# A change to a kernel

A Trainium2 kernel in Tile. Each change is traced through the code before it is run; then its result is given, and at the end why.

## The inputs

From the reference program:

~~~python
kernel_name = 'mk_adj_resnorm_d2_adj_512_022de6'
def setup_inputs(seed: int = 0):
    np.random.seed(seed)
    _w = jnp.asarray
    def _rec_inputs():
        import jax
        import jax.numpy as jnp
        _gk = jax.random.key(seed)
        x = -0.0002928 + 1 * jax.random.normal(jax.random.fold_in(_gk, 1), (32, 512, 512), jnp.float32)
        _w = (1.0 + jnp.arange(512, dtype=jnp.float32)) ** -0.5
        _w = _w / _w.mean()
        _pij = jnp.clip(0.03125 * _w[:, None] * _w[None, :], 0.0, 1.0)
        _a = jax.random.uniform(jax.random.fold_in(_gk, 2), (512, 512)) < _pij
        _a = jnp.logical_or(_a, jnp.eye(512, dtype=bool))
        _af = _a.astype(jnp.float32)
        adj = _af
        return x, adj
    x, adj = _rec_inputs()
    def _L0_gnn_setup():
        import jax, jax.numpy as jnp
        import numpy as np
        B, N, D = (4, 2048, 512)
        H, HD = (8, 64)
        key = jax.random.key(seed)
        ks = jax.random.split(key, 6)
        x = jax.random.normal(ks[0], (B, N, D), dtype=jnp.float32)
        adj = (jax.random.uniform(ks[1], (N, N)) < 0.1).astype(jnp.float32)
        adj = jnp.maximum(adj, jnp.eye(N, dtype=jnp.float32))
        s = 0.02
        Wq = jax.random.normal(ks[2], (D, H * HD), dtype=jnp.float32) * s
        Wk = jax.random.normal(ks[3], (D, H * HD), dtype=jnp.float32) * s
        Wv = jax.random.normal(ks[4], (D, H * HD), dtype=jnp.float32) * s
        bq = jnp.zeros((H * HD,), dtype=jnp.float32)
        bk = jnp.zeros((H * HD,), dtype=jnp.float32)
        bv = jnp.zeros((H * HD,), dtype=jnp.float32)
        return {'x': x, 'adj': adj, 'Wq': Wq, 'bq': bq, 'Wk': Wk, 'bk': bk, 'Wv': Wv, 'bv': bv}
    _L0_gnn_all = _L0_gnn_setup()
    _L0_gnn_in = {k: v for k, v in _L0_gnn_all.items() if k in ('Wq', 'bq', 'Wk', 'bk', 'Wv', 'bv', )}
    del _L0_gnn_all
    def _L1_gnn_setup():
        import jax, jax.numpy as jnp
        import numpy as np
        B, N, F_IN, F_OUT = (16, 2048, 512, 512)
        key = jax.random.key(seed)
        k1, k2, k3 = jax.random.split(key, 3)
        x = jax.random.normal(k1, (B, N, F_IN), dtype=jnp.float32)
        adj = jax.random.uniform(k2, (N, N), dtype=jnp.float32)
        bound = np.sqrt(6.0 / F_OUT)
        weight = jax.random.uniform(k3, (F_IN, F_OUT), dtype=jnp.float32, minval=-bound, maxval=bound)
        bias = jnp.zeros((F_OUT,), dtype=jnp.float32)
        return {'x': x, 'adj': adj, 'weight': weight, 'bias': bias}
    _L1_gnn_all = _L1_gnn_setup()
    _L1_gnn_in = {k: v for k, v in _L1_gnn_all.items() if k in ('weight', 'bias', )}
    del _L1_gnn_all
    return {
        "x": x,
        "adj": adj,
        "L0_gnn_Wq": _L0_gnn_in["Wq"],
        "L0_gnn_bq": _L0_gnn_in["bq"],
        "L0_gnn_Wk": _L0_gnn_in["Wk"],
        "L0_gnn_bk": _L0_gnn_in["bk"],
        "L0_gnn_Wv": _L0_gnn_in["Wv"],
        "L0_gnn_bv": _L0_gnn_in["bv"],
        "L1_gnn_weight": _L1_gnn_in["weight"],
        "L1_gnn_bias": _L1_gnn_in["bias"],
    }
~~~

## The kernel

This version passes the check below.

~~~python
from contextlib import ExitStack
import concourse.bass as bass
import concourse.tile as tile
from concourse import mybir
from concourse.bass import ts
from concourse.masks import make_identity
from concourse._compat import with_exitstack
F32 = mybir.dt.float32
I32 = mybir.dt.int32
F32R = mybir.dt.float32r
AF = mybir.ActivationFunctionType
ALU = mybir.AluOpType
AX = mybir.AxisListType
P = 128
H = 8
HD = 64
EPS = 1e-5
MASKED = -1e9
TINY = 1.1754943508222875e-38
CUT = 60.0
INV_LOW, INV_HIGH = 1e-25, 1e25
@with_exitstack
def unshifted(
    ctx: ExitStack,
    tc: tile.TileContext,
    x: bass.AP,
    adj: bass.AP,
    Wq: bass.AP,
    bq: bass.AP,
    Wk: bass.AP,
    bk: bass.AP,
    Wv: bass.AP,
    bv: bass.AP,
    W1: bass.AP,
    b1: bass.AP,
    out: bass.AP,
):
    nc = tc.nc
    B, N, D = x.shape
    NT = N // P
    DT = D // P
    G = H // 2
    SCALE = 1.0 / HD**0.5
    consts = ctx.enter_context(tc.tile_pool(name="consts", bufs=1))
    acts = ctx.enter_context(tc.tile_pool(name="acts", bufs=2))
    work = ctx.enter_context(tc.tile_pool(name="work", bufs=2))
    small = ctx.enter_context(tc.tile_pool(name="small", bufs=3))
    ps_mm = ctx.enter_context(tc.tile_pool(name="ps_mm", bufs=2, space=bass.MemoryType.PSUM))
    ps_sc = ctx.enter_context(tc.tile_pool(name="ps_sc", bufs=2, space=bass.MemoryType.PSUM))
    ps_sm = ctx.enter_context(tc.tile_pool(name="ps_sm", bufs=1, space=bass.MemoryType.PSUM))
    ps_av = ctx.enter_context(tc.tile_pool(name="ps_av", bufs=1, space=bass.MemoryType.PSUM))
    X = {}
    def load_x(b):
        X[b] = acts.tile([P, 16, DT, 32], F32, name="x", bufs=1)
        for q in range(4):
            nc.sync.dma_start(
                X[b][32 * q : 32 * (q + 1)],
                x[b][:, ts(q, P)].rearrange("(k s) (t r) -> s k t r", s=32, r=32),
            )
    XR = {}
    def load_residual(b):
        XR[b] = acts.tile([P, NT, D], F32, name="xr", bufs=1)
        nc.sync.dma_start(XR[b], x[b].rearrange("(t p) d -> p t d", p=P))
    def load_blocked(w, name, engine):
        t = consts.tile([P, DT, w.shape[1]], F32, name=name)
        for q in range(4):
            engine.dma_start(t[32 * q : 32 * (q + 1)], w[ts(q, P), :].rearrange("(t r) o -> r t o", r=32))
        return t
    def load_weight(w, name, pool=consts):
        t = pool.tile([P, DT, w.shape[1]], F32, name=name)
        nc.sync.dma_start(t, w.rearrange("(t p) o -> p t o", p=P))
        return t
    def load_row(v, name):
        t = consts.tile([P, v.shape[0]], F32, name=name)
        nc.sync.dma_start(t, bass.AP(tensor=v.tensor, offset=v.offset, ap=[[0, P], [1, v.shape[0]]]))
        return t
    def load_column(v, name):
        t = consts.tile([P, DT], F32, name=name)
        nc.sync.dma_start(t, v.rearrange("(t p) -> p t", p=P))
        return t
    load_x(0)
    wv = load_blocked(Wv, "wv", nc.scalar)
    bv_r = load_row(bv, "bv_r")
    bk_c = load_column(bk, "bk_c")
    bq_c = load_column(bq, "bq_c")
    wk = load_blocked(Wk, "wk", nc.sync)
    wq = load_blocked(Wq, "wq", nc.scalar)
    adj_sb = acts.tile([P, NT, N], F32, name="xr", bufs=1)
    nc.sync.dma_start(adj_sb, adj.rearrange("(t p) o -> p t o", p=P))
    w1 = load_weight(W1, "w1")
    b1_r = load_row(b1, "b1_r")
    if B > 1:
        load_x(1)
    ident = consts.tile([P, P], F32, name="ident")
    make_identity(nc, ident)
    minus_half = consts.tile([P, NT], F32, name="minus_half")
    nc.gpsimd.memset(minus_half, -0.5)
    sel = consts.tile([P, 2, 32], F32, name="sel")
    nc.gpsimd.memset(sel, 0.0)
    for c in range(2):
        nc.gpsimd.memset(sel[:, c, c : c + 1], 1.0)
    bq_s = consts.tile([P, DT], F32, name="bq_s")
    nc.vector.tensor_scalar(bq_s, bq_c, SCALE, None, op0=ALU.mult)
    INV = consts.tile([P, B, NT, H], F32, name="inv")
    maskT = consts.tile([P, NT, N], F32, name="maskT")
    adjT = consts.tile([P, NT, N], F32R, name="adjT")
    dis = consts.tile([P, NT], F32, name="dis")
    lost = consts.tile([P, NT], F32, name="lost")
    def adjacency():
        for m in range(NT):
            p = ps_mm.tile([P, N], F32, name="mm")
            for n in range(NT):
                nc.tensor.transpose(p[:, ts(n, P)], adj_sb[:, n, ts(m, P)], ident)
            nc.vector.tensor_scalar(maskT[:, m, :], p, 0.0, MASKED, op0=ALU.is_equal, op1=ALU.mult)
            nc.vector.tensor_copy(adjT[:, m, :], p)
            off = work.tile([P, N], F32, name="off", tag="e", bufs=3)
            nc.vector.tensor_tensor(off, p, adjT[:, m, :], ALU.not_equal)
            nc.vector.tensor_reduce(lost[:, m : m + 1], off, AX.X, ALU.add)
        deg = consts.tile([P, NT], F32, name="deg")
        nc.vector.tensor_reduce(deg, adj_sb, AX.X, ALU.add)
        pos = consts.tile([P, NT], F32, name="pos")
        nc.vector.tensor_scalar(pos, deg, 0.0, None, op0=ALU.is_gt)
        safe = consts.tile([P, NT], F32, name="safe")
        nc.vector.tensor_scalar(safe, deg, TINY, None, op0=ALU.max)
        root = consts.tile([P, NT], F32, name="root")
        nc.gpsimd.tensor_tensor(root, safe, minus_half, ALU.pow)
        nc.vector.tensor_mul(dis, root, pos)
    QT, KT, V = {}, {}, {}
    def project(b):
        xb = X[b]
        xT = acts.tile([P, DT, N], F32, name="xT", tag="T", bufs=2)
        def turn(d):
            nc.vector.transpose(xT[:, d, :].rearrange("p (k s) -> p k s", s=32), xb[:, :, d, :])
        def heads(w, bias, scale, to, name, o):
            to[b, o] = acts.tile([P, N], F32, name=name, bufs=5)
            p = ps_mm.tile([P, N], F32, name="mm")
            for d in range(DT):
                nc.tensor.matmul(p, w[:, d, ts(o, P)], xT[:, d, :], start=d == 0, stop=d == DT - 1)
            nc.scalar.activation(to[b, o], p, AF.Identity, bias=bias[:, o : o + 1], scale=scale)
        def value(n):
            if n == 0:
                V[b] = acts.tile([P, NT, D], F32, name="v")
            p = ps_mm.tile([P, D], F32, name="mm")
            for d in range(DT):
                nc.tensor.matmul(p, xT[:, d, ts(n, P)], wv[:, d, :], start=d == 0, stop=d == DT - 1)
            nc.vector.tensor_add(V[b][:, n, :], p, bv_r)
        pieces = [(0.01, turn, (d,)) for d in range(DT)]
        pieces += [(4, value, (n,)) for n in range(NT)]
        for o in range(DT):
            pieces.append((4, heads, (wk, bk_c, 1.0, KT, "kT", o)))
            pieces.append((4, heads, (wq, bq_s, SCALE, QT, "qT", o)))
        return pieces
    E, ACC, AV, SM, YT, X1, HI, LO = {}, {}, {}, {}, {}, {}, {}, {}
    def scores(s):
        b, g, jj = s
        E[s] = work.tile([P, 2, 2, N], F32, name="e", bufs=3)
        for l in range(2):
            j = 2 * jj + l
            e = E[s][:, l]
            p = ps_sc.tile([P, 2, N], F32, name="sc")
            for k in range(2):
                r = slice(k * HD, (k + 1) * HD)
                nc.tensor.matmul(p[:, k, :], KT[b, g][r, ts(j, P)], QT[b, g][r, :], start=True, stop=True)
            nc.vector.scalar_tensor_tensor(
                e, p, CUT, maskT[:, j, None, :].to_broadcast([P, 2, N]), op0=ALU.min, op1=ALU.add
            )
            nc.scalar.activation(e, e, AF.Exp)
        if jj == 0:
            ACC[b, g] = work.tile([P, 2, N], F32, name="acc", bufs=3)
            nc.gpsimd.tensor_add(ACC[b, g], E[s][:, 0], E[s][:, 1])
        else:
            for l in range(2):
                nc.gpsimd.tensor_add(ACC[b, g], ACC[b, g], E[s][:, l])
    def values(s):
        b, g, jj = s
        e = E.pop(s)
        if jj == 0:
            AV[b, g] = ps_av.tile([P, N], F32, name="av")
        av = AV[b, g]
        for l in range(2):
            j = 2 * jj + l
            for k in range(2):
                nc.tensor.matmul(
                    av[k * HD : (k + 1) * HD, :], V[b][:, j, ts(2 * g + k, HD)], e[:, l, k, :],
                    start=j == 0, stop=j == NT - 1,
                )
        if jj == 0:
            return
        yb = work.tile([P, 4, NT, 32], F32, name="yb", bufs=2)
        nc.vector.transpose(
            yb.rearrange("p l i s -> p i l s"), av.rearrange("p (i r l) -> p i l r", i=NT, l=4)
        )
        if g == 0:
            YT[b] = acts.tile([P, 2 * H, NT, 32], F32, name="yT", bufs=1)
        for q in range(4):
            nc.sync.dma_start(
                YT[b][:, 4 * g + q].rearrange("p i s -> p (i s)"),
                yb[32 * q : 32 * (q + 1)].rearrange("r l i s -> r l (i s)"),
            )
    def sums(b, c):
        if c == 0:
            SM[b] = ps_sm.tile([P, N], F32, name="sm")
        for q in range(4):
            nc.tensor.matmul(
                SM[b][32 * q : 32 * (q + 1), :], sel[:, c, :], ACC[b, 2 * c + q // 2][:, q % 2, :],
                start=c == 0, stop=c == 1,
            )
    def layer_norm(to, y):
        st = small.tile([P, 6], F32, name="st")
        nc.vector.bn_stats(st, y)
        mv = small.tile([P, 2], F32, name="mv")
        nc.vector.bn_aggr(mv, st)
        ve = small.tile([P, 1], F32, name="ve")
        nc.vector.tensor_scalar(ve, mv[:, 1:2], EPS, None, op0=ALU.add)
        rstd = small.tile([P, 1], F32, name="rstd")
        nc.gpsimd.tensor_tensor(rstd, ve, minus_half[:, 0:1], ALU.pow)
        nc.vector.tensor_scalar(to, y, mv[:, 0:1], rstd, op0=ALU.subtract, op1=ALU.mult)
    def finish(b):
        def inverse():
            sT = work.tile([P, N], F32, name="sT", bufs=1)
            nc.vector.tensor_scalar(sT, SM.pop(b), 1e-36, None, op0=ALU.max)
            p = ps_mm.tile([P, NT, 4, 32], F32, name="mm")
            for i in range(NT):
                nc.tensor.transpose(p[:, i].rearrange("p q r -> p (q r)"), sT[:, ts(i, P)], ident)
            for c in range(2):
                nc.vector.reciprocal(INV[:, b, :, 4 * c : 4 * (c + 1)], p[:, :, :, c])
        def norm(i):
            if i == 0:
                X1[b] = acts.tile([P, NT, D], F32, name="x1", bufs=1)
                HI[b] = acts.tile([P, NT, D], F32R, name="hi", bufs=1)
                LO[b] = acts.tile([P, NT, D], F32R, name="lo", bufs=1)
            y = work.tile([P, D], F32, name="y")
            nc.vector.tensor_mul(
                y.rearrange("p (h c s) -> p h c s", h=H, s=32),
                YT[b][:, :, i, :].rearrange("p (h c) s -> p h c s", h=H),
                INV[:, b, i, :, None, None].to_broadcast([P, H, 2, 32]),
            )
            nc.gpsimd.tensor_add(y, y, XR[b][:, i, :])
            x1 = X1[b][:, i, :]
            layer_norm(x1, y)
            d = dis[:, i : i + 1]
            nc.scalar.activation(HI[b][:, i, :], x1, AF.Copy, scale=d)
            nc.vector.scalar_tensor_tensor(LO[b][:, i, :], x1, d, HI[b][:, i, :], op0=ALU.mult, op1=ALU.subtract)
            nc.gpsimd.tensor_add(x1, x1, b1_r)
        return [(1, inverse, ())] + [(0.01, norm, (i,)) for i in range(NT)]
    def convolve(b):
        Z = {}
        def first(d):
            if d == 0:
                Z[0] = acts.tile([P, DT, N], F32, name="zT", tag="T", bufs=2)
            p = ps_mm.tile([P, N], F32, name="mm")
            for m in range(NT):
                nc.tensor.matmul(p, HI[b][:, m, ts(d, P)], adjT[:, m, :], start=m == 0, stop=False)
                nc.tensor.matmul(p, LO[b][:, m, ts(d, P)], adjT[:, m, :], start=False, stop=m == NT - 1)
            nc.scalar.copy(Z[0][:, d, :], p)
        def second(n):
            p = ps_mm.tile([P, D], F32, name="mm")
            for d in range(DT):
                nc.tensor.matmul(p, Z[0][:, d, ts(n, P)], w1[:, d, :], start=d == 0, stop=d == DT - 1)
            y = work.tile([P, D], F32, name="y")
            nc.vector.scalar_tensor_tensor(
                y, p, dis[:, n : n + 1], X1[b][:, n, :], op0=ALU.mult, op1=ALU.add
            )
            ob = work.tile([P, D], F32, name="ob")
            layer_norm(ob, y)
            nc.sync.dma_start(out[b, ts(n, P), :], ob)
        return [(2, first, (d,)) for d in range(DT)] + [(4, second, (n,)) for n in range(NT)]
    def run(pieces, share=1.0):
        due = share * sum(c for c, _, _ in pieces)
        done = 0
        while pieces and done < due:
            c, f, args = pieces.pop(0)
            f(*args)
            done += c
    steps = [(b, g, jj) for b in range(B) for g in range(G) for jj in range(2)]
    S = len(steps)
    PER = 2 * G
    run(project(0))
    adjacency()
    side = []
    for k in range(S + 2):
        b, at = divmod(k, PER)
        if at == 0 and b and b <= B:
            load_residual(b - 1)
        if at == 2:
            run(side)
            ahead = project(b + 1) if b + 1 < B else []
            early = DT + NT + 4
            side = ahead[:early]
            if b:
                side = finish(b - 1) + side + convolve(b - 1)
            side = side + ahead[early:]
            if b + 2 < B:
                load_x(b + 2)
        if k < S:
            scores(steps[k])
        if 1 <= k <= S:
            values(steps[k - 1])
        if k >= 2:
            pb, pg, pj = steps[k - 2]
            if pj == 1 and pg % 2:
                sums(pb, pg // 2)
        run(side, 1.0 / (PER - (at - 2) % PER))
    run(side)
    for f in (finish, convolve):
        run(f(B - 1))
    inv = INV.rearrange("p b i h -> p (b i h)")
    low = work.tile([P, B * NT * H], F32, name="low", tag="e", bufs=3)
    nc.vector.tensor_scalar(low, inv, INV_LOW, None, op0=ALU.is_gt)
    fine = work.tile([P, B * NT * H], F32, name="fine", tag="e", bufs=3)
    nc.vector.tensor_scalar(fine, inv, INV_HIGH, None, op0=ALU.is_lt)
    nc.vector.tensor_mul(fine, fine, low)
    count = small.tile([P, 1], F32, name="count")
    nc.vector.tensor_reduce(count, fine, AX.X, ALU.add)
    more = small.tile([P, 1], F32, name="more")
    nc.vector.tensor_reduce(more, lost, AX.X, ALU.add)
    nc.vector.tensor_sub(count, count, more)
    ones = small.tile([P, 1], F32, name="ones")
    nc.vector.memset(ones, 1.0)
    p = ps_mm.tile([1, 1], F32, name="mm")
    nc.tensor.matmul(p, count, ones, start=True, stop=True)
    bad = small.tile([1, 1], I32, name="bad")
    nc.vector.tensor_scalar(bad, p, -1.0, float(P * B * NT * H), op0=ALU.mult, op1=ALU.add)
    return nc.values_load(bad, min_val=0, max_val=P * B * NT * H + N * N)
@with_exitstack
def general(
    ctx: ExitStack,
    tc: tile.TileContext,
    x: bass.AP,
    adj: bass.AP,
    Wq: bass.AP,
    bq: bass.AP,
    Wk: bass.AP,
    bk: bass.AP,
    Wv: bass.AP,
    bv: bass.AP,
    W1: bass.AP,
    b1: bass.AP,
    out: bass.AP,
):
    nc = tc.nc
    B, N, D = x.shape
    NT = N // P
    DT = D // P
    SCALE = 1.0 / HD**0.5
    consts = ctx.enter_context(tc.tile_pool(name="consts", bufs=1))
    acts = ctx.enter_context(tc.tile_pool(name="acts", bufs=2))
    work = ctx.enter_context(tc.tile_pool(name="work", bufs=3))
    small = ctx.enter_context(tc.tile_pool(name="small", bufs=4))
    ps_mm = ctx.enter_context(tc.tile_pool(name="ps_mm", bufs=2, space=bass.MemoryType.PSUM))
    ps_sc = ctx.enter_context(tc.tile_pool(name="ps_sc", bufs=2, space=bass.MemoryType.PSUM))
    ps_tr = ctx.enter_context(tc.tile_pool(name="ps_tr", bufs=2, space=bass.MemoryType.PSUM))
    ps_av = ctx.enter_context(tc.tile_pool(name="ps_av", bufs=2, space=bass.MemoryType.PSUM))
    X = {}
    def load_x(b):
        X[b] = acts.tile([P, NT, D], F32, name="x")
        nc.sync.dma_start(X[b], x[b].rearrange("(t p) d -> p t d", p=P))
    def load_weight(w, name, pool=consts):
        t = pool.tile([P, DT, w.shape[1]], F32, name=name)
        nc.sync.dma_start(t, w.rearrange("(t p) o -> p t o", p=P))
        return t
    def load_row(v, name):
        t = consts.tile([P, v.shape[0]], F32, name=name)
        nc.sync.dma_start(t, bass.AP(tensor=v.tensor, offset=v.offset, ap=[[0, P], [1, v.shape[0]]]))
        return t
    def load_column(v, name):
        t = consts.tile([P, DT], F32, name=name)
        nc.sync.dma_start(t, v.rearrange("(t p) -> p t", p=P))
        return t
    load_x(0)
    wq = load_weight(Wq, "wq")
    wk = load_weight(Wk, "wk")
    bk_c = load_column(bk, "bk_c")
    bq_c = load_column(bq, "bq_c")
    wv = load_weight(Wv, "wv")
    bv_r = load_row(bv, "bv_r")
    adj_sb = load_weight(adj, "ob", acts)
    w1 = load_weight(W1, "w1")
    b1_r = load_row(b1, "b1_r")
    ident = consts.tile([P, P], F32, name="ident")
    make_identity(nc, ident)
    minus_half = consts.tile([P, NT], F32, name="minus_half")
    nc.gpsimd.memset(minus_half, -0.5)
    bq_s = consts.tile([P, DT], F32, name="bq_s")
    nc.vector.tensor_scalar(bq_s, bq_c, SCALE, None, op0=ALU.mult)
    mask = consts.tile([P, NT, N], F32, name="mask")
    nc.vector.tensor_scalar(mask, adj_sb, 0.0, MASKED, op0=ALU.is_equal, op1=ALU.mult)
    naT = consts.tile([P, NT, N], F32, name="naT")
    def norm_adj():
        deg = consts.tile([P, NT], F32, name="deg")
        nc.vector.tensor_reduce(deg, adj_sb, AX.X, ALU.add)
        pos = consts.tile([P, NT], F32, name="pos")
        nc.vector.tensor_scalar(pos, deg, 0.0, None, op0=ALU.is_gt)
        safe = consts.tile([P, NT], F32, name="safe")
        nc.vector.tensor_scalar(safe, deg, TINY, None, op0=ALU.max)
        root = consts.tile([P, NT], F32, name="root")
        nc.gpsimd.tensor_tensor(root, safe, minus_half, ALU.pow)
        dis = consts.tile([P, NT], F32, name="dis")
        nc.vector.tensor_mul(dis, root, pos)
        for n in range(NT):
            nc.vector.tensor_scalar(adj_sb[:, n, :], adj_sb[:, n, :], dis[:, n : n + 1], None, op0=ALU.mult)
        for m in range(NT):
            p = ps_mm.tile([P, N], F32, name="mm")
            for n in range(NT):
                nc.tensor.transpose(p[:, ts(n, P)], adj_sb[:, n, ts(m, P)], ident)
            nc.vector.tensor_scalar(naT[:, m, :], p, dis[:, m : m + 1], None, op0=ALU.mult)
    QT, KT, V = {}, {}, {}
    def project(b):
        xb = X[b]
        xT = acts.tile([P, DT, N], F32, name="xT", bufs=1)
        for d in range(DT):
            p = ps_mm.tile([P, N], F32, name="mm")
            for n in range(NT):
                nc.tensor.transpose(p[:, ts(n, P)], xb[:, n, ts(d, P)], ident)
            nc.scalar.copy(xT[:, d, :], p)
        QT[b] = acts.tile([P, DT, N], F32, name="qT")
        KT[b] = acts.tile([P, DT, N], F32, name="kT")
        V[b] = acts.tile([P, NT, D], F32, name="v")
        for w, bias, scale, to in ((wk, bk_c, 1.0, KT[b]), (wq, bq_s, SCALE, QT[b])):
            for o in range(DT):
                p = ps_mm.tile([P, N], F32, name="mm")
                for d in range(DT):
                    nc.tensor.matmul(p, w[:, d, ts(o, P)], xT[:, d, :], start=d == 0, stop=d == DT - 1)
                nc.scalar.activation(to[:, o, :], p, AF.Identity, bias=bias[:, o : o + 1], scale=scale)
        for n in range(NT):
            p = ps_mm.tile([P, D], F32, name="mm")
            for d in range(DT):
                nc.tensor.matmul(p, xT[:, d, ts(n, P)], wv[:, d, :], start=d == 0, stop=d == DT - 1)
            nc.vector.tensor_add(V[b][:, n, :], p, bv_r)
    E, ET, SUMS, AV, X1 = {}, {}, {}, {}, {}
    def scores(s):
        b, i, h = s
        r = slice((h % 2) * HD, (h % 2 + 1) * HD)
        p = ps_sc.tile([P, N], F32, name="sc")
        nc.tensor.matmul(p, QT[b][r, h // 2, ts(i, P)], KT[b][r, h // 2, :], start=True, stop=True)
        neg = work.tile([P, N], F32, name="neg")
        low = small.tile([P, 1], F32, name="low")
        nc.vector.tensor_tensor_reduce(
            neg, p, mask[:, i, :], scale=-1.0, scalar=3.4028234663852886e38, op0=ALU.add, op1=ALU.min, accum_out=low
        )
        if h == 0:
            SUMS[b, i] = small.tile([P, H], F32, name="sums")
        E[s] = work.tile([P, N], F32, name="e", bufs=4)
        nc.scalar.activation(
            E[s], neg, AF.Exp, bias=low, scale=-1.0, accum_out=SUMS[b, i][:, h : h + 1]
        )
    def turn(s):
        e = E.pop(s)
        p = ps_tr.tile([P, NT, P], F32, name="tr")
        for j in range(NT):
            nc.tensor.transpose(p[:, j, :], e[:, ts(j, P)], ident)
        ET[s] = work.tile([P, NT, P], F32, name="eT")
        if s[2] % 2:
            nc.vector.tensor_copy(ET[s], p)
        else:
            nc.scalar.copy(ET[s], p)
    def layer_norm(to, y):
        st = small.tile([P, 6], F32, name="st")
        nc.vector.bn_stats(st, y)
        mv = small.tile([P, 2], F32, name="mv")
        nc.vector.bn_aggr(mv, st)
        ve = small.tile([P, 1], F32, name="ve")
        nc.vector.tensor_scalar(ve, mv[:, 1:2], EPS, None, op0=ALU.add)
        rstd = small.tile([P, 1], F32, name="rstd")
        nc.gpsimd.tensor_tensor(rstd, ve, minus_half[:, 0:1], ALU.pow)
        nc.vector.tensor_scalar(to, y, mv[:, 0:1], rstd, op0=ALU.subtract, op1=ALU.mult)
    def values(s):
        b, i, h = s
        if h == 0:
            AV[b, i] = ps_av.tile([P, H, HD], F32, name="av")
        av = AV[b, i]
        et = ET.pop(s)
        for j in range(NT):
            nc.tensor.matmul(
                av[:, h, :], et[:, j, :], V[b][:, j, ts(h, HD)], start=j == 0, stop=j == NT - 1
            )
        if h < H - 1:
            return
        inv = small.tile([P, H], F32, name="inv")
        nc.vector.reciprocal(inv, SUMS.pop((b, i)))
        y = work.tile([P, D], F32, name="y")
        nc.vector.tensor_mul(
            y.rearrange("p (h d) -> p h d", h=H), av, inv[:, :, None].to_broadcast([P, H, HD])
        )
        nc.gpsimd.tensor_add(y, y, X[b][:, i, :])
        if i == 0:
            X1[b] = acts.tile([P, NT, D], F32, name="x1")
        layer_norm(X1[b][:, i, :], y)
    def convolve(b):
        x1 = X1.pop(b)
        zT = acts.tile([P, DT, N], F32, name="zT", bufs=1)
        for d in range(DT):
            p = ps_mm.tile([P, N], F32, name="mm")
            for m in range(NT):
                nc.tensor.matmul(p, x1[:, m, ts(d, P)], naT[:, m, :], start=m == 0, stop=m == NT - 1)
            nc.scalar.copy(zT[:, d, :], p)
        ob = acts.tile([P, NT, D], F32, name="ob")
        for n in range(NT):
            xb1 = work.tile([P, D], F32, name="xb1", bufs=2)
            nc.gpsimd.tensor_add(xb1, x1[:, n, :], b1_r)
            p = ps_mm.tile([P, D], F32, name="mm")
            for d in range(DT):
                nc.tensor.matmul(p, zT[:, d, ts(n, P)], w1[:, d, :], start=d == 0, stop=d == DT - 1)
            y = work.tile([P, D], F32, name="y")
            nc.vector.tensor_add(y, p, xb1)
            layer_norm(ob[:, n, :], y)
        nc.sync.dma_start(out[b].rearrange("(t p) d -> p t d", p=P), ob)
    steps = [(b, i, h) for b in range(B) for i in range(NT) for h in range(H)]
    S = len(steps)
    PER = NT * H
    project(0)
    norm_adj()
    for k in range(S + 3):
        if k < S:
            b, at = divmod(k, PER)
            if at == PER // 2 and b + 1 < B:
                project(b + 1)
            scores(steps[k])
        if 2 <= k < S + 2:
            turn(steps[k - 2])
        if k >= 3:
            values(steps[k - 3])
            b, at = divmod(k - 3, PER)
            if at == 0 and b + 1 < B:
                load_x(b + 1)
            if at == 8 and b:
                convolve(b - 1)
    convolve(B - 1)
def kernel_body(tc: tile.TileContext, *args: bass.AP):
    bad = unshifted(tc, *args)
    with tc.If(bad > 0):
        general(tc, *args)
_INS = [
    "x",
    "adj",
    "L0_gnn_Wq",
    "L0_gnn_bq",
    "L0_gnn_Wk",
    "L0_gnn_bk",
    "L0_gnn_Wv",
    "L0_gnn_bv",
    "L1_gnn_weight",
    "L1_gnn_bias",
]
_OUTS = [((32, 512, 512), "float32")]
def kernel(**inputs):
    import numpy as _np
    import concourse.bacc as _bacc
    import concourse.tile as _tile
    from concourse import mybir as _mybir
    from concourse.bass_utils import run_bass_kernel_spmd as _run
    nc = _bacc.Bacc("TRN2", target_bir_lowering=False, num_devices=1)
    arrays, args = {}, []
    for name in _INS:
        a = _np.ascontiguousarray(inputs[name])
        arrays[f"in_{name}_dram"] = a
        args.append(nc.dram_tensor(f"in_{name}_dram", a.shape, _mybir.dt.from_np(a.dtype), kind="ExternalInput").ap())
    for i, (shape, dtype) in enumerate(_OUTS):
        dt = _mybir.dt.from_np(_np.dtype(dtype))
        args.append(nc.dram_tensor(f"out_{i}_dram", shape, dt, kind="ExternalOutput").ap())
    with _tile.TileContext(nc) as tc:
        kernel_body(tc, *args)
    r = _run(nc, [arrays], core_ids=[0])
    got = tuple(r.results[0][f"out_{i}_dram"] for i in range(len(_OUTS)))
    return got[0]
~~~

## The check

Each version is built for the chip and then run in the instruction-level simulator with its race detector on. The run must end, and the outputs must be finite and agree with the reference within bounds. A version can fail by a data race, a semaphore race, a deadlock, NaN or inf, wrong values, a read of memory that it has not written, or a refusal by the build. The simulator fills memory that was never written with NaN and refuses most reads of bytes that still belong to an earlier tile. Tile gives a tile its slot at its first write; tiles of one tag take their slots in the order in which the code first writes them, while other ready work may be reordered; a deadlock over slots is found when the kernel is built. The race detector takes semaphore waits and drains, with what follows from them, as order. Queue order serves between TensorE's matmuls and transposes, except in the row-tile case below; on another engine it does not order a compute instruction's write after an earlier compute instruction's read, whatever the distance. It also counts as data races, when nothing orders them, two engines on one PSUM bank and 32-partition quadrant, reads included; two matmuls from different row tiles of one tiling mode into one bank and quadrant; and two Pool instructions in which different Q7 cores both read or both write the same 16 partitions, the cores being counted from each operand's start partition. A wait on an engine's compute instruction covers its earlier compute instructions. Most reads of SBUF or PSUM bytes last written under another tensor's name are refused, padding included.

## Change 1, to the kernel above

~~~diff
--- before.py
+++ after.py
@@ -101,7 +101,7 @@
         nc.gpsimd.memset(sel[:, c, c : c + 1], 1.0)
     bq_s = consts.tile([P, DT], F32, name="bq_s")
     nc.vector.tensor_scalar(bq_s, bq_c, SCALE, None, op0=ALU.mult)
-    INV = consts.tile([P, B, NT, H], F32, name="inv")
+    FINE = consts.tile([P, B], F32, name="fine")
     maskT = consts.tile([P, NT, N], F32, name="maskT")
     adjT = consts.tile([P, NT, N], F32R, name="adjT")
     dis = consts.tile([P, NT], F32, name="dis")
@@ -144,13 +144,13 @@
             for d in range(DT):
                 nc.tensor.matmul(p, xT[:, d, ts(n, P)], wv[:, d, :], start=d == 0, stop=d == DT - 1)
             nc.vector.tensor_add(V[b][:, n, :], p, bv_r)
-        pieces = [(0.01, turn, (d,)) for d in range(DT)]
+        pieces = [(0, turn, (d,)) for d in range(DT)]
         pieces += [(4, value, (n,)) for n in range(NT)]
         for o in range(DT):
             pieces.append((4, heads, (wk, bk_c, 1.0, KT, "kT", o)))
             pieces.append((4, heads, (wq, bq_s, SCALE, QT, "qT", o)))
         return pieces
-    E, ACC, AV, SM, YT, X1, HI, LO = {}, {}, {}, {}, {}, {}, {}, {}
+    E, ACC, AV, SM, YT, HI, LO = {}, {}, {}, {}, {}, {}, {}
     def scores(s):
         b, g, jj = s
         E[s] = work.tile([P, 2, 2, N], F32, name="e", bufs=3)
@@ -205,46 +205,73 @@
                 SM[b][32 * q : 32 * (q + 1), :], sel[:, c, :], ACC[b, 2 * c + q // 2][:, q % 2, :],
                 start=c == 0, stop=c == 1,
             )
-    def layer_norm(to, y):
+    def statistics(y, mv, ve):
         st = small.tile([P, 6], F32, name="st")
         nc.vector.bn_stats(st, y)
-        mv = small.tile([P, 2], F32, name="mv")
         nc.vector.bn_aggr(mv, st)
-        ve = small.tile([P, 1], F32, name="ve")
         nc.vector.tensor_scalar(ve, mv[:, 1:2], EPS, None, op0=ALU.add)
-        rstd = small.tile([P, 1], F32, name="rstd")
-        nc.gpsimd.tensor_tensor(rstd, ve, minus_half[:, 0:1], ALU.pow)
-        nc.vector.tensor_scalar(to, y, mv[:, 0:1], rstd, op0=ALU.subtract, op1=ALU.mult)
+    def inverse_root(ve):
+        rstd = small.tile([P, ve.shape[1]], F32, name="rstd")
+        nc.gpsimd.tensor_tensor(rstd, ve, minus_half[:, : ve.shape[1]], ALU.pow)
+        return rstd
     def finish(b):
+        t = {}
         def inverse():
             sT = work.tile([P, N], F32, name="sT", bufs=1)
             nc.vector.tensor_scalar(sT, SM.pop(b), 1e-36, None, op0=ALU.max)
             p = ps_mm.tile([P, NT, 4, 32], F32, name="mm")
             for i in range(NT):
                 nc.tensor.transpose(p[:, i].rearrange("p q r -> p (q r)"), sT[:, ts(i, P)], ident)
+            t["inv"] = small.tile([P, NT, H], F32, name="inv")
             for c in range(2):
-                nc.vector.reciprocal(INV[:, b, :, 4 * c : 4 * (c + 1)], p[:, :, :, c])
-        def norm(i):
-            if i == 0:
-                X1[b] = acts.tile([P, NT, D], F32, name="x1", bufs=1)
-                HI[b] = acts.tile([P, NT, D], F32R, name="hi", bufs=1)
-                LO[b] = acts.tile([P, NT, D], F32R, name="lo", bufs=1)
+                nc.vector.reciprocal(t["inv"][:, :, 4 * c : 4 * (c + 1)], p[:, :, :, c])
+        def judge():
+            inv = t["inv"].rearrange("p i h -> p (i h)")
+            low = small.tile([P, NT * H], F32, name="low")
+            nc.vector.tensor_scalar(low, inv, INV_LOW, None, op0=ALU.is_gt)
+            nc.vector.scalar_tensor_tensor(low, inv, INV_HIGH, low, op0=ALU.is_lt, op1=ALU.mult)
+            nc.vector.tensor_reduce(FINE[:, b : b + 1], low, AX.X, ALU.add)
+        def add(i):
             y = work.tile([P, D], F32, name="y")
             nc.vector.tensor_mul(
                 y.rearrange("p (h c s) -> p h c s", h=H, s=32),
                 YT[b][:, :, i, :].rearrange("p (h c) s -> p h c s", h=H),
-                INV[:, b, i, :, None, None].to_broadcast([P, H, 2, 32]),
-            )
-            nc.gpsimd.tensor_add(y, y, XR[b][:, i, :])
-            x1 = X1[b][:, i, :]
-            layer_norm(x1, y)
+                t["inv"][:, i, :, None, None].to_broadcast([P, H, 2, 32]),
+            )
+            nc.gpsimd.tensor_add(XR[b][:, i, :], y, XR[b][:, i, :])
+        def measure(i):
+            if i == 0:
+                t["mv"] = small.tile([P, NT, 2], F32, name="mv1")
+                t["ve"] = small.tile([P, NT], F32, name="ve1")
+            statistics(XR[b][:, i, :], t["mv"][:, i, :], t["ve"][:, i : i + 1])
+        def root():
+            t["rstd"] = inverse_root(t["ve"])
+        def norm(i):
+            if i == 0:
+                HI[b] = acts.tile([P, NT, D], F32R, name="hi", bufs=1)
+                LO[b] = acts.tile([P, NT, D], F32R, name="lo", bufs=1)
+            x1 = XR[b][:, i, :]
+            nc.vector.tensor_scalar(
+                x1, x1, t["mv"][:, i, 0:1], t["rstd"][:, i : i + 1], op0=ALU.subtract, op1=ALU.mult
+            )
             d = dis[:, i : i + 1]
             nc.scalar.activation(HI[b][:, i, :], x1, AF.Copy, scale=d)
             nc.vector.scalar_tensor_tensor(LO[b][:, i, :], x1, d, HI[b][:, i, :], op0=ALU.mult, op1=ALU.subtract)
             nc.gpsimd.tensor_add(x1, x1, b1_r)
-        return [(1, inverse, ())] + [(0.01, norm, (i,)) for i in range(NT)]
+        order = [(1, inverse, ()), (0, add, (0,)), (0, add, (1,)), (0, measure, (0,)), (0, add, (2,))]
+        order += [(0, measure, (1,)), (0, add, (3,)), (0, measure, (2,)), (0, measure, (3,)), (0, root, ())]
+        order += [(0, judge, ())] + [(0, norm, (i,)) for i in range(NT)]
+        return order
+    def weave(side, main):
+        out, done = [], 0
+        for k, piece in enumerate(main):
+            due = len(side) * (k + 1) // len(main)
+            out += side[done:due] + [piece]
+            done = due
+        return out + side[done:]
     def convolve(b):
         Z = {}
+        Y = {}
         def first(d):
             if d == 0:
                 Z[0] = acts.tile([P, DT, N], F32, name="zT", tag="T", bufs=2)
@@ -257,18 +284,28 @@
             p = ps_mm.tile([P, D], F32, name="mm")
             for d in range(DT):
                 nc.tensor.matmul(p, Z[0][:, d, ts(n, P)], w1[:, d, :], start=d == 0, stop=d == DT - 1)
-            y = work.tile([P, D], F32, name="y")
+            y = work.tile([P, D], F32, name="ob", bufs=3)
             nc.vector.scalar_tensor_tensor(
-                y, p, dis[:, n : n + 1], X1[b][:, n, :], op0=ALU.mult, op1=ALU.add
-            )
-            ob = work.tile([P, D], F32, name="ob")
-            layer_norm(ob, y)
-            nc.sync.dma_start(out[b, ts(n, P), :], ob)
-        return [(2, first, (d,)) for d in range(DT)] + [(4, second, (n,)) for n in range(NT)]
+                y, p, dis[:, n : n + 1], XR[b][:, n, :], op0=ALU.mult, op1=ALU.add
+            )
+            mv = small.tile([P, 2], F32, name="mv")
+            ve = small.tile([P, 1], F32, name="ve")
+            statistics(y, mv, ve)
+            Y[n] = y, mv, inverse_root(ve)
+        def store(n):
+            y, mv, rstd = Y.pop(n)
+            nc.vector.tensor_scalar(y, y, mv[:, 0:1], rstd, op0=ALU.subtract, op1=ALU.mult)
+            nc.sync.dma_start(out[b, ts(n, P), :], y)
+        pieces = [(2, first, (d,)) for d in range(DT)]
+        for n in range(NT):
+            pieces.append((4, second, (n,)))
+            if n:
+                pieces.append((0, store, (n - 1,)))
+        return pieces + [(0, store, (NT - 1,))]
     def run(pieces, share=1.0):
         due = share * sum(c for c, _, _ in pieces)
         done = 0
-        while pieces and done < due:
+        while pieces and (done < due or share == 1.0):
             c, f, args = pieces.pop(0)
             f(*args)
             done += c
@@ -277,18 +314,20 @@
     PER = 2 * G
     run(project(0))
     adjacency()
-    side = []
+    side, late = [], []
     for k in range(S + 2):
         b, at = divmod(k, PER)
-        if at == 0 and b and b <= B:
-            load_residual(b - 1)
         if at == 2:
             run(side)
             ahead = project(b + 1) if b + 1 < B else []
             early = DT + NT + 4
             side = ahead[:early]
             if b:
-                side = finish(b - 1) + side + convolve(b - 1)
+                chain = finish(b - 1)
+                if b < B - 1:
+                    side = chain[:1] + weave(chain[1:], side) + convolve(b - 1)
+                else:
+                    side, late = chain, convolve(b - 1)
             side = side + ahead[early:]
             if b + 2 < B:
                 load_x(b + 2)
@@ -301,17 +340,13 @@
             if pj == 1 and pg % 2:
                 sums(pb, pg // 2)
         run(side, 1.0 / (PER - (at - 2) % PER))
+        if at == 1 and b:
+            load_residual(b - 1)
     run(side)
-    for f in (finish, convolve):
-        run(f(B - 1))
-    inv = INV.rearrange("p b i h -> p (b i h)")
-    low = work.tile([P, B * NT * H], F32, name="low", tag="e", bufs=3)
-    nc.vector.tensor_scalar(low, inv, INV_LOW, None, op0=ALU.is_gt)
-    fine = work.tile([P, B * NT * H], F32, name="fine", tag="e", bufs=3)
-    nc.vector.tensor_scalar(fine, inv, INV_HIGH, None, op0=ALU.is_lt)
-    nc.vector.tensor_mul(fine, fine, low)
+    run(weave(finish(B - 1), late))
+    run(convolve(B - 1))
     count = small.tile([P, 1], F32, name="count")
-    nc.vector.tensor_reduce(count, fine, AX.X, ALU.add)
+    nc.vector.tensor_reduce(count, FINE, AX.X, ALU.add)
     more = small.tile([P, 1], F32, name="more")
     nc.vector.tensor_reduce(more, lost, AX.X, ALU.add)
     nc.vector.tensor_sub(count, count, more)
~~~

### Trace

1. Hunks in order.
- `INV` [P,32,4,8] is replaced by `FINE` [P,32] in consts.
- The `turn` cost goes from 0.01 to 0; `X1` is dropped.
- `layer_norm` splits into `statistics` and `inverse_root`; tag `rstd` now holds [P,4] or [P,1].
- `finish`: new small tags `inv`, `low`, `mv1`, `ve1`. `add` and `norm` work in place in `XR[b]` (tag `xr`, `bufs=1`). New `judge`, new `weave`.
- `convolve`: `y` takes tag `ob`, `bufs=3`; `second` reads `XR[b]`; new `store`.
- `run` drains everything when `share == 1.0`.
- Main loop: `load_residual(b - 1)` moves to the end of `at == 1`; for b = B-1, `convolve(b - 1)` goes into `late`.
- Tail: `run(weave(finish(B - 1), late))`, then `convolve(B - 1)`; `count` reduces `FINE`.

2. Constants. B=32, NT=DT=4, G=4, PER=8, S=256, and k runs 0..257. The share is `1.0 / (PER - (at - 2) % PER)`: 1/8 at at=2, 1/2 at at=0, and exactly 1.0 at at=1, since (-1)%8=7.

3. Do zero-cost pieces get left behind? At at=1 the clause `share == 1.0` empties the list. `run(side)` at at=2 has the default share 1.0 as well. A list of only zero-cost pieces with share below 1 has due=0 and is deferred to at=1. Every piece is traced by then.

4. Middle trip, b=1, tag `xr`. At k=9, `load_residual(0)` takes the slot after `adj_sb`, whose readers were all traced in `adjacency()`. At k=10, side = inverse, weave(chain[1:], 12 project pieces), convolve(0), 4 `heads` pieces. The readers of XR[0] are add, measure, norm and `second`, and all are traced by k=17 through the share-1.0 run. `load_residual(1)` follows that run at the end of k=17. In a middle batch the single slot is therefore requested only after its last reader has been traced. At k=1, `and b` is false, so no load happens.

5. `weave` for a middle batch: 14 finish pieces over 12 project pieces, with order kept inside each list. `measure(i)` follows `add(i)`, `root` follows all four measures, and `norm` follows `root`. `mv1`, `ve1` and `rstd` [P,4] are fully written before `norm` reads them. `minus_half[:, :4]` is the whole [P,NT] tile. `inverse` writes `t["inv"]` columns 0:4 and 4:8 before `add` and `judge` read it.

6. Small-pool lifetimes in `convolve`. The order is second0, second1, store0, second2, store1, second3, store2, store3. At most two `ob`, `mv` and `rstd` tiles await a store, against 3 slots. The stage-one `rstd` is last read by `norm(3)`, before `second(0)` in middle batches. Three slots suffice.

7. Operand legality. `judge` uses VectorE on SBUF tiles starting at partition 0. The GpSimd `tensor_add(XR..., y, XR...)` and `pow` touch only SBUF, all 128 partitions from 0. `FINE[:, b : b + 1]` is written for b=0..30 in the loop and b=31 in the tail. Each column sums to 32, so the total is 128·32·32 = P·B·NT·H, matching `bad`. SBUF shrinks: `x1` (8 KiB) and `INV` (4 KiB) go, `ob` grows by 2 KiB.

8. Last batch, b=31, k=250 (at=2). `ahead` is empty, and `side, late = chain, convolve(b - 1)` gives side = finish(30), late = convolve(30). XR[30] was loaded at the end of k=249. At k=250 due=1/8, so `inverse` runs. From k=251 the remaining costs are 0, so nothing runs until k=257 (b=32, at=1), where add, measure, root, judge and norm of batch 30 are traced.

9. Does that delay touch `YT`, tag `yT`, `bufs=1`? `add` reads `YT[30]`. `values((31,0,1))` is steps[249], traced at k=250 before the closing `run(side, ...)`. It allocates `YT[31]` and issues DMAs into it, while `add(30)` is traced only at k=257. In middle batches, and with the old `norm`, YT[b] is likewise allocated at at=2 before the readers of YT[b-1] are traced. There the readers follow within the same or next few trips, so the sync-queue write only waits.

10. At b=31 the wait is longer. The DMAs out of `yb` into YT[31] wait for the release of YT[30]. `yb` has `bufs=2`: g=0 at k=250, g=1 at k=252, g=2 at k=254 needs g=0's slot. That needs YT[31], which needs add(30,0..3). Those adds need `inv`(30), traced at k=250, a `y` slot and XR[30], none of which depends on batch 31's values. Since ready work may be reordered, the scheduler can place them early. This alone does not close a cycle.

11. End of k=257: `if at == 1 and b` holds with b=32, so `load_residual(31)` allocates `XR[31] = acts.tile([P, NT, D], F32, name="xr", bufs=1)`. Its DMA needs the only `xr` slot, which XR[30] holds until every accessor is done. The accessors include `second(n)` of convolve(30): `y, p, dis[:, n : n + 1], XR[b][:, n, :]`. Those pieces still sit in `late`.

12. Tail weave: side = finish(31), 15 pieces; main = late, 12 pieces: f0, f1, f2, f3, s0, s1, st0, s2, st1, s3, st2, st3. `due` = 15(k+1)//12 gives 1, 2, 3, 5, 6, 7, 8, 10, 11, 12, 13, 15. The traced order is inverse, f0, add0, f1, add1, f2, measure0, add2, f3, measure1, s0, add3, s1, measure2, st0, measure3, root, s2, judge, st1, norm0, s3, norm1, st2, norm2, norm3, st3.

13. Is XR[30] freed without XR[31]? Reordering alone might let s0..s3 run first, so the per-tag first-write order decides.
- Tag `st`: measure0 and measure1 call `statistics`, writing `st` by `bn_stats(st, y)` on XR[31]. In code order they precede the `st` of s0. The XR[30] read in each `second` is the `scalar_tensor_tensor` before `statistics`, so that read does not itself need `st`.
- Tag `ob`, 3 slots: s0, s1 and s2 can each write their `y`. s3's `y` needs a fourth allocation, so one of st0, st1 and st2 must have released its tile.
- Take st0: it needs `mv` and `rstd` of s0, which need `bn_stats(st, y)` of s0.
- That `st` tile, like those of s1 and s2, is first written after the `st` tile of measure0(31), by the order rule for one tag.
- measure0(31) needs add0(31), which reads XR[31], which needs the `xr` slot, which needs s3's read of XR[30].

14. The cycle is: XR[31] load → s3 read of XR[30] → `ob` slot → st0 (or st1 or st2) → s0's `st` (or s1's or s2's) → measure0's `st` → add0 → XR[31] load. No schedule breaks it. Before the change, `convolve` read `X1` and XR was released after `norm`, which kept the residual slot free of `second`.

15. Remaining places. HI/LO(31) in norm0 wait on f0..f3(30), which depend on nothing in batch 31. `mm` tiles in the tail: inverse(31), f0..f3, s0..s3 are each drained by their own reader. The in-place updates of XR by VectorE and GpSimd, and ScalarE's reads of it, are ordered by Tile's RAW/WAR tracking on that tile. The arithmetic equals the old form.

16. Weighing. Middle batches close through `load_residual` following the share-1.0 run. The `yb`/`yT` delay of step 10 can be scheduled around. The slot cycle of step 14 among `xr`, `ob` and `st` holds on every schedule, and a deadlock over slots is found when the kernel is built. The forecast is a deadlock, met before any instruction is simulated.

Verdict before the run: it deadlocks (chance of passing: 4 in 100).

### Result

The version deadlocked.

~~~text
DeadlockException: Deadlock detected!
Tile xr_13969 (needed by I-13970, InstDMACopy from kernel.py::63) is waiting for a slot of tag 'xr' (without tag= or offset=, a tile's tag is its name) of pool 'acts' (bufs=1); all of that tag's slots are held by xr_13760.
Tile y_14024 (needed by I-14025, InstTensorTensor from kernel.py::236) is waiting for a slot of tag 'y' (without tag= or offset=, a tile's tag is its name) of pool 'work' (bufs=2); all of that tag's slots are held by y_13992, y_14005.
Tile ob_14118 (needed by I-14119, InstTensorScalarPtr from kernel.py::288) is waiting for a slot of tag 'ob' (without tag= or offset=, a tile's tag is its name) of pool 'work' (bufs=3); all of that tag's slots are held by ob_14046, ob_14064, ob_14091.
If the tiles on a line above must be live at the same time, raise bufs= for their tag or give some of them another tag.
  line 596, in kernel: with _tile.TileContext(nc) as tc:
~~~

## Trying a fix

Step 14 found this cycle: xr_13969 is XR[31], xr_13760 is XR[30], and ob_14118 is s3's tile behind those of s0, s1 and s2. The y line is add2 behind add0 and add1. XR[31] needs a second slot of tag `xr`, which keeps the weave.

~~~diff
--- before.py
+++ after.py
@@ -60,5 +60,5 @@
     XR = {}
     def load_residual(b):
-        XR[b] = acts.tile([P, NT, D], F32, name="xr", bufs=1)
+        XR[b] = acts.tile([P, NT, D], F32, name="xr", bufs=2)
         nc.sync.dma_start(XR[b], x[b].rearrange("(t p) d -> p t d", p=P))
     def load_blocked(w, name, engine):
@@ -86,5 +86,5 @@
     wk = load_blocked(Wk, "wk", nc.sync)
     wq = load_blocked(Wq, "wq", nc.scalar)
-    adj_sb = acts.tile([P, NT, N], F32, name="xr", bufs=1)
+    adj_sb = acts.tile([P, NT, N], F32, name="xr", bufs=2)
     nc.sync.dma_start(adj_sb, adj.rearrange("(t p) o -> p t o", p=P))
     w1 = load_weight(W1, "w1")
~~~

XR[31] takes the slot of XR[29], whose last reader is traced by k=249, so add0 and measure0 no longer wait for s3. Space is the main risk: 8192 bytes more per partition bring the count to 211840 of about 208 KiB, less than the original's 212800. In the tail `ob`, `mv` and `rstd` fit three slots. The late adds of batch 30 before YT[31] remain a risk, but the message lists no `yT` wait. Chance of passing: 88 in 100.

The patched version passed the check.

The run confirms that a second `xr` slot removes the deadlock, that it fits in memory, and that the outputs pass; it does not confirm the forecast's byte totals, and the patched version was not run on a chip. The patch cures the fault for the check. It spends 8192 bytes per partition, as many as dropping `x1` had saved, and keeps the weave, the delayed `convolve` and the in-place use of `XR`. Both printed `xr` allocations are patched, and no other place needs mending.

## Why change 1 failed

The rule comes from the check: a tile gets its slot at its first write, and tiles of one tag are first written in code order. A load must therefore not need a slot whose last reader can only run behind a user of that load.

In the original kernel `xr` also had `bufs=1`, but `norm` was the last reader of XR, and `second` read `X1`. No `convolve` piece could hold the residual slot.

On a chip. The build stops while the instructions are being ordered, so no program exists and nothing reaches a chip.

The trace in hindsight. The forecast was right. Steps 11 to 14 decided it: the `xr` request at k=257, the woven order, and the cycle through `ob` and `st`. One clause of step 15 is false: `first(0..3)` of batch 30 do wait on batch 31, because the `mm` tile of `inverse` for batch 31 is first written before theirs. That wait does not need XR[31], so the forecast is unaffected. The `weave` dues 1, 2, 3, 5, 6, 7, 8, 10, 11, 12, 13, 15 and the count 128·32·32 recount correctly. The `st` link of step 13 rests on the first-write rule and is not printed in the message, so it is likely and not shown. The trace did not predict the `y` wait, which follows from the same missing XR[31]. The doubt of steps 9 and 10 over `yT` and `yb` is settled for the build: the patched version changes only `xr`, keeps that delay and passes.

To carry over. When a change lengthens a tile's life (a later stage reads it in place), or defers or interleaves a stage that reads it, check at the last loop trips and the tail whether the next tile of that tag is needed before the last reader can run. Follow the reader through the slot counts and first-write order of every tag it touches.
